# A change to a kernel

A Trainium2 kernel in raw Bass for eight cores. Each change is traced through the code before it is run; then its result is given, and at the end why.

## The inputs

From the reference program:

~~~python
kernel_name = 'mk_seq_preln_d1_jaxref_1024_db268a'
def setup_inputs(seed: int = 0):
    np.random.seed(seed)
    _w = jnp.asarray
    def _L0_attn_setup():
        import jax, jax.numpy as jnp
        import numpy as np
        NUM_HEADS = 1
        LN_EPS = 1e-05
        key = jax.random.key(seed)
        ks = jax.random.split(key, 4)
        B, L, D = (8, 4096, 1024)
        x = jax.random.normal(ks[0], (B, L, D), dtype=jnp.float32)
        qkv_w = jax.random.normal(ks[1], (3 * D, D), dtype=jnp.float32) * np.float32(np.sqrt(1.0 / D))
        qkv_b = jnp.zeros((3 * D,), dtype=jnp.float32)
        proj_w = jax.random.normal(ks[2], (D, D), dtype=jnp.float32) * np.float32(np.sqrt(1.0 / D))
        proj_b = jnp.zeros((D,), dtype=jnp.float32)
        return {'x': x, 'norm_w': jnp.ones((D,), dtype=jnp.float32), 'norm_b': jnp.zeros((D,), dtype=jnp.float32), 'qkv_w': qkv_w, 'qkv_b': qkv_b, 'proj_w': proj_w, 'proj_b': proj_b}
    _L0_attn_in = _L0_attn_setup()
    def _L0_ffn_setup():
        import jax, jax.numpy as jnp
        import numpy as np
        MANT_BITS = 8
        _PWL_X = jnp.linspace(-4.0, 4.0, 33, dtype=jnp.float32)
        _PWL_Y = 0.5 * _PWL_X * (1.0 + jax.lax.erf(_PWL_X / jnp.sqrt(jnp.float32(2.0))))
        def float2fix(x, mantissa_bits):
            s = jnp.float32(2.0 ** mantissa_bits)
            q = jnp.round(x * s) / s
            return x + jax.lax.stop_gradient(q - x)
        def pwlin_gelu_basic(x, mantissa_bits_in, mantissa_bits_out):
            xq = float2fix(x, mantissa_bits_in)
            y = jnp.interp(xq, _PWL_X, _PWL_Y)
            y = jnp.where(xq > 4.0, xq, jnp.where(xq < -4.0, jnp.float32(0.0), y))
            return float2fix(y, mantissa_bits_out)
        key = jax.random.key(seed)
        k_x, k_w1, k_b1, k_w2, k_b2 = jax.random.split(key, 5)
        dim, ff_dim = (1024, 4096)
        B, S = (32, 512)
        sc1 = 1.0 / np.sqrt(dim)
        sc2 = 1.0 / np.sqrt(ff_dim)
        return {'x': jax.random.normal(k_x, (B, S, dim), dtype=jnp.float32), 'w1': jax.random.uniform(k_w1, (dim, ff_dim), jnp.float32, -sc1, sc1), 'b1': jax.random.uniform(k_b1, (ff_dim,), jnp.float32, -sc1, sc1), 'w2': jax.random.uniform(k_w2, (ff_dim, dim), jnp.float32, -sc2, sc2), 'b2': jax.random.uniform(k_b2, (dim,), jnp.float32, -sc2, sc2)}
    _L0_ffn_in = _L0_ffn_setup()
    _d = {
        "L0_attn_x": _L0_attn_in["x"],
        "L0_attn_norm_w": _L0_attn_in["norm_w"],
        "L0_attn_norm_b": _L0_attn_in["norm_b"],
        "L0_attn_qkv_w": _L0_attn_in["qkv_w"],
        "L0_attn_qkv_b": _L0_attn_in["qkv_b"],
        "L0_attn_proj_w": _L0_attn_in["proj_w"],
        "L0_attn_proj_b": _L0_attn_in["proj_b"],
        "L0_ffn_w1": _L0_ffn_in["w1"],
        "L0_ffn_b1": _L0_ffn_in["b1"],
        "L0_ffn_w2": _L0_ffn_in["w2"],
        "L0_ffn_b2": _L0_ffn_in["b2"],
    }
    _x0 = _d["L0_attn_x"]
    _d["L0_attn_x"] = jax.random.normal(jax.random.fold_in(jax.random.key(seed), 1), (16, 2048, 1024), dtype=_x0.dtype)
    del _x0
    return _d
~~~

## The kernel

This version passes the check below. Parts that the changes do not touch are left out, as marked.

~~~python
import contextlib
import numpy as np
import ml_dtypes
import concourse.bass as bass
import concourse.mybir as mybir
from concourse.bass_utils import run_bass_kernel_spmd
F32 = mybir.dt.float32
BF16 = mybir.dt.bfloat16
I32 = mybir.dt.int32
AF = mybir.ActivationFunctionType
ALU = mybir.AluOpType
AX = mybir.AxisListType
T = 4096
TB = 2048
NB = 16
D = 1024
FF = 4096
NF = 32
# ... lines 19 to 24 stand in the diff
CAP = 229344
OFF_Z = BASE
OFF_WQ = OFF_Z + 32768
OFF_WK = OFF_WQ + 16384
OFF_P = OFF_WK + 16384
OFF_GW = OFF_P + 16384
OFF_WV = OFF_GW + 16384
OFF_TM = OFF_WV + 16384
OFF_ZT = OFF_TM + 16384
OFF_N = OFF_ZT + 32768
OFF_EZ = OFF_N + 16384
OFF_RING = OFF_EZ + 4096
OFF_RB = OFF_RING + 6 * 4096
OFF_NW = OFF_RB + 4096
OFF_ROWS = OFF_NW + 4096
OFF_BVR = OFF_ROWS + 4096
OFF_SMALL = OFF_BVR + 2048
DTB = {F32: 4, BF16: 2, I32: 4}
LO = [0, 1, 2, 3]
HI = [4, 5, 6, 7]
XB = [LO, HI]
YB = [HI, LO]
G_GROUPS = [(0, 512, 1024, 0, 0), (1, 640, 1024, 1, 0), (7, 896, 1024, 1, 384), (2, 768, 1024, 2, 0),
# ... lines 48 to 53 left out
TR_PLACE = {7: (1, 0), 6: (2, 0), 5: (3, 0), 4: (0, 0), 3: (0, 512), 2: (3, 640), 1: (2, 768)}
RING_UNITS = ([("T", 0, k) for k in range(8)] + [("X", 1, t) for t in range(16)]
              + [("T", 0, 8), ("O", 0, 0), ("O", 0, 1), ("T", 0, 9), ("O", 0, 2)]
              + [unit for i in range(6) for unit in (("O", 0, 3 + i), ("T", 0, 10 + i))]
              + [("O", 0, m) for m in range(9, 16)]
              + [("T", 1, k) for k in range(16)] + [("O", 1, m) for m in range(16)])
# ... lines 60 to 66 stand in the diff
    def din(name, shape, dtype=F32):
        return nc.dram_tensor(name, shape, dtype, kind="ExternalInput").ap()
    xs = din("xs", [T, D])
# ... lines 70 to 90 left out
    with contextlib.ExitStack() as stack:
        E = stack.enter_context
        def sb(name, shape, dtype, off):
            need = DTB[dtype]
            for s_ in shape[1:]:
                need *= s_
            assert off + need <= CAP, (name, off, need)
            return nc.alloc_sbuf_tensor_at(name, list(shape), dtype, offset=off)
# ... lines 99 to 104 left out
        wv = sb("wv", [128, 8, 1024], BF16, OFF_WV)
        t1m = sb("t1m", [128, 8, 1024], BF16, OFF_TM)
        mm_ = sb("mm_", [128, 8, 1024], BF16, OFF_TM)
# ... lines 108 to 124 left out
        bvr = sb("bvr", [128, 8, 32], BF16, OFF_BVR)
        mrow = [sb(f"mrow{i}", [128, 1024], F32, off)
                for i, off in enumerate((OFF_N + 8192, OFF_ROWS, OFF_NW, OFF_N + 8192))]
        w1 = sb("w1", [128, 32, 1024], BF16, OFF_Z)
        w2 = [sb(f"w2{'ab'[h]}", [128, 32, 512], BF16, OFF_P + 32768 * h) for h in range(2)]
        yt = sb("yt", [128, 8, 4, 4, 128], BF16, OFF_ZT)
        z2cm = [sb("z2cmA", [128, 8, 512], BF16, OFF_NW), sb("z2cmB", [128, 8, 512], BF16, OFF_RING)]
        ub = sb("ub", [128, 512], I32, OFF_RING + 8192)
        xh = [sb(f"xh{i}", [128, 512], F32, OFF_RING + 12288 + 2048 * i) for i in range(NX)]
        kb = [sb(f"kb{i}", [128, 512], I32, OFF_N + 2048 * i) for i in range(3)]
        rb_off = [OFF_N + 14336, OFF_BVR, OFF_EZ, OFF_EZ + 2048, OFF_RING + 10240]
        rbits = [sb(f"rbits{i}", [128, 512], I32, rb_off[i]) for i in range(5)]
        ga_off = [OFF_N + 6144, OFF_N + 8192, OFF_RING + 20480]
# ... lines 138 to 143 stand in the diff
            for s_ in shape[1:]:
                need *= s_
            off = small_next[0]
            small_next[0] = off + (need + 31) // 32 * 32
            return sb(name, shape, dtype, off)
# ... lines 149 to 153 left out
        nwc, nbc, bvc, b1c = cols[:, 0:8], cols[:, 8:16], cols[:, 16:24], cols[:, 24:56]
# ... lines 155 to 180 left out
        c025 = small("c025", [128, 1])
        ones = small("ones", [128, 1])
        warm = small("warm", [128, 1])
        pf = E(nc.psum_tensor("pf", [128, 4096], F32))
        def bank(i, n=512, off=0):
# ... lines 186 to 192 stand in the diff
                 "v_max", "v_mb", "v_bv", "v_bvs", "v_bvr", "v_rc", "v_m", "v_n", "v_rb",
                 "v_x1", "v_bn2", "v_st2", "v_sr2", "v_bits", "v_ar", "v_d", "v_mul", "v_h", "v_u", "v_o",
                 "a_sd", "a_z", "a_sdx", "a_tr", "a_t1", "a_exp", "a_w", "a_m", "a_n", "a_tl", "a_sd2",
                 "a_z2", "a_k", "a_g", "a_i",
                 "g_acc", "g_ms", "g_nms2", "g_zt", "g_rb", "g_d", "g_b2"]
        S = {n: E(nc.semaphore(n)) for n in names}
        d_ring = [E(nc.semaphore(f"d_ring{i}")) for i in range(6)]
        d_x1st = [E(nc.semaphore(f"d_x1st{i}")) for i in range(4)]
        d_z2st = [E(nc.semaphore(f"d_z2st{i}")) for i in range(2)]
        d_z2cm = [E(nc.semaphore(f"d_z2cm{i}")) for i in range(2)]
# ... lines 203 to 210 left out
        d_w1 = [E(nc.semaphore(f"d_w1{i}")) for i in range(8)]
# ... lines 212 to 214 left out
        def sync_program(s):
# ... lines 216 to 223 left out
            def load(u):
                if u >= 6:
                    wait_slot(u)
                kind, b, i = RING_UNITS[u]
                if kind == "T":
                    src = xt_h[b][128 * (i % 8):128 * (i % 8 + 1), 1024 * (i // 8):1024 * (i // 8 + 1)]
                else:
                    src = x_tile(16 * b + i)
                s.dma_start(out=ring[u % 6][:], in_=src).then_inc(d_ring[u % 6], 16)
# ... lines 233 to 240 left out
            def load_bias_rows():
                s.dma_start(out=bqk[0:2, :], in_=bq2_h).then_inc(S["d_rows"], 16)
                s.dma_start(out=bqk[32:34, :], in_=bk2_h).then_inc(S["d_rows"], 16)
            def load_z2cm(c, js=range(8)):
                for j in js:
                    s.dma_start(out=z2cm[c % 2][:, j, :],
                                in_=z2scr[512 * c:512 * (c + 1), 128 * j:128 * (j + 1)],
                                transpose=True).then_inc(d_z2cm[c % 2], 16)
# ... lines 249 to 251 left out
            s.dma_start(out=xin[0][:, 512:1024], in_=xs[0:128, 512:1024]).then_inc(S["d_half"], 16)
            for t in range(1, 16):
                s.dma_start(out=xin[t][:], in_=x_tile(t)).then_inc(d_xin[t], 16)
            s.dma_start(out=nwb[:], in_=nwb_h).then_inc(S["d_nwb"], 16)
            for dst, src in ((ident[:], ident_h), (cols[:], cols_h), (c2[:], c2_h)):
                s.dma_start(out=dst, in_=src).then_inc(S["d_const"], 16)
            s.wait_ge(d_wv[0], 32)
            s.dma_start(out=nbb[:], in_=nbb_h).then_inc(S["d_nbb"], 16)
            load_bias_rows()
            store_means(0)
            s.dma_start(out=rbb[:, 256:512], in_=pbg_h).then_inc(S["d_pb"], 16)
# ... lines 263 to 265 left out
            s.wait_ge(S["pe_s"], 8)
# ... lines 267 to 269 left out
            def store_z2(g):
                s.wait_ge(S["a_z2"], g + 1)
                s.dma_start(out=z2scr[128 * g:128 * (g + 1), :], in_=z2b[g % 2][:]).then_inc(d_z2st[g % 2], 16)
            def out_stores(b):
                u = UNIT["T", 0, 8] + 6 if b == 0 else UNIT["O", 1, 6]
                for m in range(16):
                    g = 16 * b + m
                    last = min(UNIT["O", b, min(m + 1, 15)] + 6, UNIT["O", b, 15])
                    while u <= last:
                        load(u)
# ... lines 280 to 285 stand in the diff
                        store_z2(g - 1)
                store_z2(16 * b + 15)
            out_stores(0)
            s.wait_ge(S["pe_out"], 16)
# ... lines 290 to 292 left out
            for u in range(UNIT["T", 1, 0], UNIT["T", 1, 6]):
                load(u)
            load_mean_row(1, 1)
# ... lines 296 to 302 stand in the diff
            s.wait_ge(d_z2st[1], 128)
# ... lines 304 to 309 stand in the diff
            s.wait_ge(S["a_tl"], 32)
            for i in range(4):
                s.wait_ge(d_x1st[i], 128)
            for i in range(2):
                s.wait_ge(d_z2st[i], 256)
# ... lines 315 to 324 left out
            for n in range(64):
                c, k = n // 8, n % 8
                if k == 0 and c < 6:
                    s.wait_ge(S["pe_h"], 32 * (c + 1))
# ... lines 329 to 335 left out
        def tensor_program(t):
# ... lines 337 to 341 left out
            def transposes(b, j):
                if j == 7 or b == 1:
                    t.wait_ge(S["d_const"], 48)
# ... lines 345 to 426 left out
            def m_stage(b):
                t.wait_ge(S["a_exp"], 8 * b + 6)
                for qt in range(8):
# ... lines 430 to 432 left out
                    for i in range(4):
                        mm = t.matmul(bank(XB[b][i]), wsm[:, qt, 128 * (i // 2):128 * (i // 2 + 1)],
                                      pw[:, qt, 512 * (i % 2):512 * (i % 2 + 1)], start=(qt == 0), stop=(qt == 7))
                        if qt == 7:
                            mm.then_inc(S["pe_m"], 1)
                for i in range(4, 16):
                    if i >= 8:
                        wait_m(b, i - 8)
                    kt, h = i // 2, i % 2
                    bk = (XB[b] + YB[b])[i % 8]
                    for qt in range(8):
                        mm = t.matmul(bank(bk), wsm[:, qt, 128 * kt:128 * (kt + 1)],
                                      pw[:, qt, 512 * h:512 * (h + 1)], start=(qt == 0), stop=(qt == 7))
                    mm.then_inc(S["pe_m"], 1)
            def wait_n_slot(b, s):
# ... lines 448 to 457 stand in the diff
                    if b == 0 and kt % 4 == 0:
                        t.wait_ge(d_wv[kt // 4], 32)
# ... lines 460 to 489 stand in the diff
                if m >= 2:
                    t.wait_ge(S["v_x1"], g - 1)
# ... lines 492 to 497 stand in the diff
                    for h in range(2):
                        mm = t.matmul(bank(pair + h), zt[:, d, 128 * m:128 * (m + 1)],
                                      nn[:, d, 512 * h:512 * (h + 1)], start=(d == 0), stop=(d == 7))
                mm.then_inc(S["pe_out"], 1)
            t.wait_ge(S["v_set"], 1)
            for c in range(16):
# ... lines 504 to 506 left out
                for idx in G_ORDER[:11]:
                    mm = g_mm(0, idx, c, start=(c == 0 and G_GROUPS[idx][4] == 0), stop=(c == 15))
                    if c == 15:
                        mm.then_inc(S["pe_g"], 1)
            t.wait_ge(S["v_g"], 1)
            for c in range(16):
                mm = g_mm(0, 11, c, start=(c == 0), stop=(c == 15))
            mm.then_inc(S["pe_g"], 1)
# ... lines 515 to 536 left out
            col_sums(0, XB[0][3])
            for i in range(12, 16):
                t1_tile(0, i)
# ... lines 540 to 546 stand in the diff
                elif k == 5:
                    t.wait_ge(S["v_sc"], 2)
# ... lines 549 to 551 left out
                for idx in G_SLOTS[k]:
                    for c in range(16):
                        if k == 0:
                            t.wait_ge(S["a_z"], 16 + c + 1)
                        mm = g_mm(1, idx, c, start=(c == 0), stop=(c == 15))
                    mm.then_inc(S["pe_g"], 1)
# ... lines 558 to 575 left out
                t1_tile(1, i)
            t.wait_ge(S["v_x1"], 16)
# ... lines 578 to 607 stand in the diff
                    if ft == 0 and c >= 1:
                        t.wait_ge(S["v_u"], 8 * (c - 1) + tt + 1)
                    elif ft == 0 and tt == 0:
                        t.wait_ge(S["v_x1"], 32)
                    mm = t.matmul(bank(tt), y_tile(c, ft, tt), w2[0][:, ft, :], start=(ft == 0), stop=(ft == 31))
                    if ft == 31:
                        mm.then_inc(S["pe_o"], 1)
            def second_half(c, tt, r):
                if r == 0:
# ... lines 617 to 620 left out
                    else:
                        t.wait_ge(S["a_k"], 31 + tt)
                if c == 0 and tt == 0 and r == 0:
                    t.wait_ge(S["d_w2b"], 128)
                if tt == 0:
                    t.wait_ge(S["a_i"], 32 * c + 24 + r + 1)
                for q in range(4):
                    mm = t.matmul(bank(HALF1_BANKS[tt % 2]), y_tile(c, 8 * q + r, tt), w2[1][:, 8 * q + r, :],
# ... lines 629 to 636 stand in the diff
                            first_half(0, 2 * ft - 32)
                            first_half(0, 2 * ft - 31)
                        elif ft >= 8:
                            first_half(0, ft - 8 if ft < 24 else ft - LAG)
                    elif ft < LAG:
                        second_half(c - 1, 0, ft)
                        first_half(c - 1, 32 - LAG + ft)
                    elif ft < 10:
                        for grp in (2 * ft - LAG, 2 * ft - LAG + 1):
# ... lines 646 to 663 left out
        def vector_program(v):
# ... lines 665 to 751 left out
            def softmax_tile(b, qt, between):
                n = 8 * b + qt
                pair = score_pair(b, qt)
                v.wait_ge(S["pe_s"], n + 1)
# ... lines 756 to 763 left out
            def bias_v(j):
                v.wait_ge(d_wv[j // 4], 32)
                if j == 0:
                    v.wait_ge(S["d_nbb"], 16)
# ... lines 768 to 771 left out
            def bias_v_rows():
# ... lines 773 to 775 left out
                for j in range(8):
                    v.tensor_scalar(out=bvr[:, j, :], in0=ident[:, 0:32], scalar1=0.0, scalar2=bvs[:, j:j + 1],
                                    op0=ALU.mult, op1=ALU.add).then_inc(S["v_bvr"], 1)
            def m_evict(b, i):
                v.wait_ge(S["pe_m"], 16 * b + i + 1)
# ... lines 781 to 797 stand in the diff
                g = 16 * b + m
                pair = YB[b][2 * (m % 2)]
                v.wait_ge(S["pe_out"], g + 1)
                v.wait_ge(S["g_rb"], g + 1)
                v.scalar_tensor_tensor(out=xo[g % 4][:], in0=pf[:, 512 * pair:512 * pair + 1024],
# ... lines 803 to 818 left out
            def out_stage(b):
                for m in range(16):
                    if b == 0:
                        for k in OUT0_SLOTS.get(m, []):
                            v.wait_ge(S["pe_g"], 12 + G_SLOTS[k][-1] + 1)
                            for idx in G_SLOTS[k]:
                                gram_evict(1, idx)
                        if m == 0:
                            columns(1, 0)
                            mean_evict(1)
                    x1_tile(b, m)
                    if m >= 1:
                        x1_scale(16 * b + m - 1)
                    x1_stats(16 * b + m)
                x1_scale(16 * b + 15)
# ... lines 834 to 889 left out
            out_stage(0)
            for i in range(1, 16, 2):
                t1_evict(1, i)
            bias_rows(1)
            for qt in range(8):
# ... lines 895 to 938 stand in the diff
                    v.wait_ge(S["pe_o"], 4 * c + tt + 1)
                elif c == 7 and tt < 2:
# ... lines 941 to 948 left out
                v.tensor_tensor(out=ub[:], in0=bank(6 + tt % 2 if h else tt),
                                in1=b2b[:, 512 * h:512 * (h + 1)], op=ALU.add).then_inc(S["v_u"], 1)
                v.wait_ge(S["v_u"], n + 1)
                v.wait_ge(d_xh[n % NX], 16 * (n // NX + 1))
# ... lines 953 to 968 stand in the diff
                    if c >= 2 and ft == 0:
                        out_half(8 * (c - 2) + 7)
                    elif c >= 1 and ft in out_steps:
                        out_half(8 * (c - 1) + out_steps[ft])
                    elif n == 255:
# ... lines 974 to 976 left out
        def scalar_program(a):
            a.wait_ge(S["v_set"], 1)
            a.activation(out=warm[:], in_=ceps[:], func=AF.Sqrt)
            def std(g):
                a.wait_ge(S["v_st"], g + 1)
                a.activation(out=sd[:, g:g + 1], in_=mv[:, g, 1:2], func=AF.Sqrt, bias=ceps2[:],
                             scale=float(1.0 + EPS)).then_inc(S["a_sd"], 1)
            def normalise(g):
# ... lines 985 to 996 left out
                a.activation(out=Z[:, g % 16, cs], in_=src[:, cs], func=AF.Identity, bias=nms[:, g:g + 1],
                             scale=sr[:, g:g + 1]).then_inc(S["a_z"], 1)
            def std_residual(b):
                o = slice(16 * b, 16 * (b + 1))
                a.wait_ge(S["v_st"], 16 * (b + 1))
                a.activation(out=sdx[:, o], in_=mv[:, o, 1], func=AF.Sqrt, bias=ceps[:],
                             scale=1.0).then_inc(S["a_sdx"], 1)
            def mirror(b, j):
                bk, off = TR_PLACE[j]
                a.wait_ge(S["pe_tr"], 7 * b + 8 - j)
                a.activation(out=gm[:, j, 0:128 * j], in_=bank16(bk)[:, off:off + 128 * j], func=AF.Copy,
                             scale=1.0).then_inc(S["a_tr"], 1)
            def t1_evict(b, i):
# ... lines 1010 to 1014 left out
                a.activation(out=t1m[:, d, 512 * h:512 * (h + 1)], in_=bank(YB[b][3 - i % 4]), func=AF.Copy,
                             scale=1.0).then_inc(S["a_t1"], 1)
            def weights(b, qt):
                n = 8 * b + qt
                a.wait_ge(S["v_rc"], n + 1)
                a.activation(out=wsm[:, qt, :], in_=eb[n % 2][:], func=AF.Copy,
                             scale=rc[:, n:n + 1]).then_inc(S["a_w"], 1)
            def exponentials(b):
                if b == 0:
                    a.wait_ge(S["pe_sum"], 1)
                else:
                    a.wait_ge(d_z2st[0], 128)
                    a.wait_ge(d_z2st[1], 128)
                for qt in range(8):
# ... lines 1029 to 1033 left out
                    a.activation(out=eb[n % 2][:], in_=pf[:, 512 * pair:512 * pair + 1024], func=AF.Exp,
                                 bias=mxb[:, n:n + 1], scale=SCALE,
# ... lines 1036 to 1038 left out
                weights(b, 7)
            def m_evict(b, i):
                a.wait_ge(S["pe_m"], 16 * b + i + 1)
# ... lines 1042 to 1055 stand in the diff
                for q in range(4):
                    a.dma_start(out=rbscr[b:b + 1, 256 * q:256 * (q + 1)],
                                in_=rbb[32 * q:32 * q + 1, 0:256]).then_inc(S["d_rbst"], 16)
            def spread_row(b):
                a.wait_ge(S["d_rbst"], 64 * (b + 1))
                a.dma_start(out=rbb[:], in_=rbscr[b].partition_broadcast(128)).then_inc(S["d_rbb"], 16)
            def residual(b, m):
                g = 16 * b + m
                u = UNIT["O", b, m]
                landed(a, u)
                if m == 0:
                    a.wait_ge(S["pe_n"], 16 * (b + 1))
                    a.wait_ge(S["v_a12"], b + 1)
                    a.wait_ge(S["pe_rb"], b + 1)
# ... lines 1070 to 1072 left out
                a.activation(out=xo[g % 4][:], in_=ring[u % 6][:], func=AF.Identity, bias=A2[:, g:g + 1],
                             scale=A1[:, g:g + 1]).then_inc(S["a_tl"], 1)
            def std2(g):
                a.wait_ge(S["v_st2"], g + 1)
                a.activation(out=sd2[:, g:g + 1], in_=mv2[:, g, 1:2], func=AF.Sqrt, bias=ceps[:],
                             scale=1.0).then_inc(S["a_sd2"], 1)
            def normalise2(b, g):
# ... lines 1080 to 1084 left out
                if m >= 2:
                    a.wait_ge(d_z2st[g % 2], 128 * b + 16 * (m // 2))
                a.activation(out=z2b[g % 2][:], in_=xo[g % 4][:], func=AF.Identity, bias=nms2[:, g:g + 1],
                             scale=sr2[:, g:g + 1]).then_inc(S["a_z2"], 1)
            def hidden(n):
# ... lines 1090 to 1115 stand in the diff
                residual(b, 1)
                for m in range(16):
                    if b == 0 and m == 11:
                        for j in (7, 6, 5, 4):
                            mirror(1, j)
                    if b == 0 and m == 13:
                        for j in (3, 2, 1):
                            mirror(1, j)
                    if m + 2 < 16:
                        residual(b, m + 2)
# ... lines 1126 to 1132 stand in the diff
            std(1)
            normalise(1)
# ... lines 1135 to 1164 left out
            out_stage(0)
            t1_evict(1, 0)
            normalise2(0, 15)
            for i in range(2, 16, 2):
                t1_evict(1, i)
# ... lines 1170 to 1191 stand in the diff
                if b == 1:
                    g_.wait_ge(S["a_w"], 8)
# ... lines 1194 to 1217 left out
            def centre(b, k):
                u = UNIT["T", b, k]
                h, j = k // 8, k % 8
                if j == 0:
                    g_.wait_ge(d_mrow[2 * b + h], 16)
                    if b == 1:
                        g_.wait_ge(S["pe_out"], 8 * (h + 1))
# ... lines 1225 to 1237 left out
            def load_w1(i):
                g_.dma_start(out=pair(w1, i), in_=w1_h[i]).then_inc(d_w1[i // 2], 16)
            def load_w2a(k):
                g_.dma_start(out=w2[0][:, 4 * k:4 * k + 4, :].rearrange("p a b -> p (a b)"),
                             in_=w2_h[0, k]).then_inc(d_w2a[k], 16)
# ... lines 1243 to 1270 left out
            g_.wait_ge(S["d_rbb"], 16)
# ... lines 1272 to 1281 left out
            g_.wait_ge(S["pe_g"], 24)
            for k in range(16):
# ... lines 1284 to 1295 stand in the diff
            add_row(1, 2)
            for m in range(1, 17):
                scale_tile(15 + m)
                if m + 2 < 16:
                    add_row(1, m + 2)
            for i in range(2):
# ... lines 1302 to 1308 stand in the diff
            g_.wait_ge(S["d_b2"], 16)
            g_.tensor_scalar(out=b2b[:], in0=b2b[:], scalar1=256.0, scalar2=None,
                             op0=ALU.mult).then_inc(S["g_b2"], 1)
            for n in range(32, 256):
                g_.wait_ge(S["a_g"], n + 1)
                g_.tensor_tensor(out=gb[n % 3][:], in0=gb[n % 3][:], in1=ga[n % 3][:],
                                 op=ALU.subtract).then_inc(S["g_d"], 1)
        blk = E(nc.Block())
        blk.sync(sync_program)
        blk.tensor(tensor_program)
        blk.vector(vector_program)
# ... lines 1320 to 1323 left out
def kernel(L0_attn_x, L0_attn_norm_w, L0_attn_norm_b, L0_attn_qkv_w, L0_attn_qkv_b,
# ... lines 1325 to 1331 left out
    w1, b1, w2, b2 = f32(L0_ffn_w1), f32(L0_ffn_b1), f32(L0_ffn_w2), f32(L0_ffn_b2)
# ... lines 1333 to 1363 left out
~~~

## The check

Each version is built for the chip and then run in the instruction-level simulator with its race detector on. The run must end, and the outputs must be finite and agree with the reference within bounds. A version can fail by a data race, a semaphore race, a deadlock, NaN or inf, wrong values, a read of memory that it has not written, or a refusal by the build. The simulator fills memory that was never written with NaN and refuses most reads of bytes that still belong to an earlier tile.

## Change 1, to the kernel above

~~~diff
--- before.py
+++ after.py
@@ -19,6 +19,7 @@
 LAG = 5
 N_TOKENS = [[24], [25, 26], [27], [28, 29], [30], [31], [], [], []]
 NX = 4
+NE = 8
 SCALE = float(np.float32(1.0) / np.float32(np.sqrt(np.float32(2048.0))))
 EPS = 1e-5
 BASE = 1152
@@ -60,7 +61,13 @@
 UNIT = {unit: u for u, unit in enumerate(RING_UNITS)}
 def score_pair(b, qt):
     return (XB[b] if qt % 4 < 2 else YB[b])[2 * (qt % 2)]
+def n_bank(b, s):
+    return [4, 5, 6, 7, 2, 3][s % 6] if b == 1 else s % 8
+def n_slot(b, i):
+    return i if i < 8 else i + 2 - b
 def h_bank(n):
+    if n < NE:
+        return n % 2
     return 4 + (n % 4 if n < 32 else n % 2)
 def build_program():
     nc = bass.Bass("TRN2", target_bir_lowering=False, dynamic_dma_scratch_size=1024)
@@ -138,6 +145,19 @@
         gb_off = [OFF_N + 10240, OFF_N + 12288, OFF_RING + 22528]
         ga = [sb(f"ga{i}", [128, 512], F32, ga_off[i]) for i in range(3)]
         gb = [sb(f"gb{i}", [128, 512], F32, gb_off[i]) for i in range(3)]
+        kbe = [sb(f"kbe{i}", [128, 512], I32, OFF_P + 8192 + 2048 * i) for i in range(2)]
+        gae = [sb(f"gae{i}", [128, 512], F32, OFF_P + 12288 + 2048 * i) for i in range(2)]
+        gbe = [sb(f"gbe{i}", [128, 512], F32, OFF_GW + 2048 * i) for i in range(2)]
+        rbe = [sb(f"rbe{i}", [128, 512], I32, OFF_GW + 4096 + 2048 * i) for i in range(2)]
+        ye = sb("ye", [128, NE, 512], BF16, OFF_GW + 8192)
+        def kb_of(n):
+            return kbe[n % 2] if n < NE else kb[(n - NE) % 3]
+        def ga_of(n):
+            return gae[n % 2] if n < NE else ga[(n - NE) % 3]
+        def gb_of(n):
+            return gbe[n % 2] if n < NE else gb[(n - NE) % 3]
+        def rbits_of(n):
+            return rbe[n % 2] if n < NE else rbits[(n - NE) % 5]
         small_next = [OFF_SMALL]
         def small(name, shape, dtype=F32):
             need = DTB[dtype]
@@ -186,7 +206,7 @@
             return pf[:, 512 * i + off:512 * i + off + n]
         def bank16(i):
             return pf[:, 512 * i:512 * (i + 1)].bitcast(BF16)
-        names = ["d_const", "d_nwb", "d_nbb", "d_rows", "d_pb", "d_rbst", "d_rbb", "d_b2", "d_ms", "d_w2b", "d_half",
+        names = ["d_const", "d_nwb", "d_nbb", "d_rows", "d_pb", "d_rbst", "d_rbb", "d_b2", "d_ms", "d_w2b", "d_half", "d_ye",
                  "pe_g", "pe_mt", "pe_tr", "pe_t1", "pe_sum", "pe_mv", "pe_s", "pe_m", "pe_n", "pe_rb", "pe_out",
                  "pe_h", "pe_y", "pe_o",
                  "v_set", "v_z", "v_mt", "v_bn", "v_st", "v_sr", "v_nms", "v_ap", "v_a12", "v_g", "v_t1", "v_sc", "v_col", "v_rows",
@@ -280,6 +300,11 @@
                         u += 1
                     if b == 0 and m == 8:
                         store_means(1)
+                    if b == 1 and m == 11:
+                        s.wait_ge(S["pe_out"], 24)
+                        s.wait_ge(S["a_i"], NE)
+                        s.dma_start(out=yt[:, :, 0, :, :].rearrange("p r t k -> p r (t k)"), in_=ye[:]
+                                    ).then_inc(S["d_ye"], 16)
                     s.wait_ge(S["v_x1"], g + 1)
                     s.dma_start(out=x1scr[128 * g:128 * (g + 1), :], in_=xo[g % 4][:]).then_inc(d_x1st[g % 4], 16)
                     if m >= 1:
@@ -296,7 +321,7 @@
             s.wait_ge(S["g_rb"], 16)
             s.wait_ge(S["v_x1"], 16)
             s.dma_start(out=rbb[:, 256:512], in_=pbg_h).then_inc(S["d_pb"], 16)
-            for u in range(UNIT["T", 1, 6], UNIT["O", 1, 6]):
+            for u in range(UNIT["T", 1, 6], UNIT["O", 1, 0]):
                 load(u)
             s.wait_ge(S["g_zt"], 24)
             s.wait_ge(d_z2st[0], 128)
@@ -304,6 +329,8 @@
             load_z2cm(0, range(4))
             s.wait_ge(S["pe_s"], 16)
             load_z2cm(0, range(4, 8))
+            for u in range(UNIT["O", 1, 0], UNIT["O", 1, 6]):
+                load(u)
             out_stores(1)
             s.wait_ge(S["g_rb"], 32)
             s.dma_start(out=b2b[:], in_=b2b_h).then_inc(S["d_b2"], 16)
@@ -448,10 +475,42 @@
                 if s == 8:
                     t.wait_ge(S["v_rb"], b + 1)
                 else:
-                    j = s if s < 8 else s - 2
+                    j = s if s < 8 else s - 2 + b
                     t.wait_ge(S["v_n"] if j % 2 else S["a_n"], 8 * b + j // 2 + 1)
-            def n_stage(b):
-                ring_banks = XB[b] + YB[b]
+            def w1_col(ft, j):
+                o = 512 * (j % 2) + 128 * (ft % 4)
+                return slice(o, o + 128)
+            def ffn1(c, ft):
+                n = 32 * c + ft
+                if n >= 34:
+                    t.wait_ge(S["a_k"], n - 1)
+                elif n >= NE + 4:
+                    t.wait_ge(S["a_k"], n - 3)
+                elif 2 <= n < NE:
+                    t.wait_ge(S["a_k"], n - 1)
+                if c == 0 and ft % 4 == 0:
+                    t.wait_ge(d_w1[ft // 4], 32)
+                for j in range(8):
+                    mm = t.matmul(bank(h_bank(n)), w1[:, 4 * (ft // 4) + j // 2, w1_col(ft, j)],
+                                  z2cm[c % 2][:, j, :], start=(j == 0), stop=(j == 7))
+                mm.then_inc(S["pe_h"], 1)
+            def n_tile(b, s):
+                if s == 8:
+                    t.wait_ge(S["v_bvr"], 8)
+                    for kt in range(8):
+                        for q in range(4):
+                            o = 512 * n_bank(b, s) if b == 1 else 512 * XB[b][0]
+                            mm = t.matmul(pf[32 * q:32 * q + 32, o:o + 256], bvr[:, kt, :],
+                                          mm_[:, kt, 256 * q:256 * (q + 1)], start=(kt == 0), stop=(kt == 7))
+                    mm.then_inc(S["pe_rb"], 1)
+                else:
+                    i = s if s < 8 else s - 2 + b
+                    d, h = i // 2, i % 2
+                    for kt in range(8):
+                        mm = t.matmul(bank(n_bank(b, s)), wv[:, kt, 128 * d:128 * (d + 1)],
+                                      mm_[:, kt, 512 * h:512 * (h + 1)], start=(kt == 0), stop=(kt == 7))
+                    mm.then_inc(S["pe_n"], 1)
+            def n_first(b):
                 for i in range(8, 12):
                     wait_m(b, i)
                 for kt in range(8):
@@ -460,30 +519,28 @@
                     wait_m(b, 2 * kt)
                     wait_m(b, 2 * kt + 1)
                     for i in range(4):
-                        mm = t.matmul(bank(ring_banks[i]), wv[:, kt, 128 * (i // 2):128 * (i // 2 + 1)],
+                        mm = t.matmul(bank(n_bank(b, i)), wv[:, kt, 128 * (i // 2):128 * (i // 2 + 1)],
                                       mm_[:, kt, 512 * (i % 2):512 * (i % 2 + 1)], start=(kt == 0), stop=(kt == 7))
                         if kt == 7:
                             mm.then_inc(S["pe_n"], 1)
+            def n_stage_0():
+                n_first(0)
                 for s in range(4, 18):
                     if s == 9:
                         continue
                     if s >= 8:
-                        wait_n_slot(b, 1 if s == 17 else s - 8)
-                    bk = ring_banks[s % 8]
-                    if s == 8:
-                        t.wait_ge(S["v_bvr"], 8)
-                        for kt in range(8):
-                            for q in range(4):
-                                mm = t.matmul(pf[32 * q:32 * q + 32, 512 * bk:512 * bk + 256], bvr[:, kt, :],
-                                              mm_[:, kt, 256 * q:256 * (q + 1)], start=(kt == 0), stop=(kt == 7))
-                        mm.then_inc(S["pe_rb"], 1)
-                    else:
-                        i = s if s < 8 else s - 2
-                        d, h = i // 2, i % 2
-                        for kt in range(8):
-                            mm = t.matmul(bank(bk), wv[:, kt, 128 * d:128 * (d + 1)],
-                                          mm_[:, kt, 512 * h:512 * (h + 1)], start=(kt == 0), stop=(kt == 7))
-                        mm.then_inc(S["pe_n"], 1)
+                        wait_n_slot(0, 1 if s == 17 else s - 8)
+                    n_tile(0, s)
+            def n_stage_1():
+                n_first(1)
+                for s in range(4, 17):
+                    if s >= 6:
+                        wait_n_slot(1, s - 6)
+                    n_tile(1, s)
+                    if s == 4:
+                        t.wait_ge(d_z2cm[0], 128)
+                    if s < 4 + NE:
+                        ffn1(0, s - 4)
             def out_tile(b, m):
                 g = 16 * b + m
                 pair = YB[b][2 * (m % 2)]
@@ -492,6 +549,8 @@
                 if m % 8 == 0:
                     t.wait_ge(S["g_zt"], g + 8)
                 for d in range(8):
+                    if b == 1 and m == 0 and d == 0:
+                        t.wait_ge(S["a_k"], NE)
                     if m == 0:
                         t.wait_ge(S["a_n"], 8 * b + max(d + 1, 6))
                         t.wait_ge(S["v_n"], 8 * b + max(d + 1, 6))
@@ -540,7 +599,7 @@
             matvecs(0)
             scores(0)
             m_stage(0)
-            n_stage(0)
+            n_stage_0()
             def gram_slot(k):
                 if k < 3:
                     wait_n_slot(0, [10, 11, 17][k])
@@ -578,30 +637,17 @@
             matvecs(1)
             scores(1)
             m_stage(1)
-            n_stage(1)
+            n_stage_1()
             for m in range(16):
                 out_tile(1, m)
-            def w1_col(ft, j):
-                o = 512 * (j % 2) + 128 * (ft % 4)
-                return slice(o, o + 128)
             HALF1_BANKS = [6, 7]
             def y_tile(c, ft, tt):
                 q, r = ft // 8, ft % 8
                 return yt[:, r, q, tt, :] if c % 2 == 0 else yt[:, r, tt, q, :]
-            def ffn1(c, ft):
-                n = 32 * c + ft
-                if n >= 34:
-                    t.wait_ge(S["a_k"], n - 1)
-                elif n >= 4:
-                    t.wait_ge(S["a_k"], n - 3)
-                if c == 0 and ft % 4 == 0:
-                    t.wait_ge(d_w1[ft // 4], 32)
-                for j in range(8):
-                    mm = t.matmul(bank(h_bank(n)), w1[:, 4 * (ft // 4) + j // 2, w1_col(ft, j)],
-                                  z2cm[c % 2][:, j, :], start=(j == 0), stop=(j == 7))
-                mm.then_inc(S["pe_h"], 1)
             def first_half(c, ft):
                 t.wait_ge(S["a_i"], 32 * c + ft + 1)
+                if c == 0 and ft == 0:
+                    t.wait_ge(S["d_ye"], 16)
                 if c == 0 and ft % 4 == 0:
                     t.wait_ge(d_w2a[ft // 4], 16)
                 for tt in range(4):
@@ -629,8 +675,9 @@
                                   start=(r == 0 and q == 0), stop=(r == 7 and q == 3))
                 mm.then_inc(S["pe_y"], 1)
             for c in range(8):
-                t.wait_ge(d_z2cm[c % 2], 128 * (c // 2 + 1))
-                for ft in range(32):
+                if c >= 1:
+                    t.wait_ge(d_z2cm[c % 2], 128 * (c // 2 + 1))
+                for ft in range(NE if c == 0 else 0, 32):
                     ffn1(c, ft)
                     if c == 0:
                         if 24 <= ft < 27:
@@ -781,17 +828,16 @@
                 v.tensor_copy(out=mm_[:, i // 2, 512 * (i % 2):512 * (i % 2 + 1)],
                               in_=bank((XB[b] + YB[b])[i % 8])).then_inc(S["v_m"], 1)
             def n_evict(b, i):
-                s = i if i < 8 else i + 2
                 v.wait_ge(S["pe_n"], 16 * b + i + 1)
                 if i == 1:
                     v.wait_ge(S["g_zt"], 8 if b == 0 else 32)
                 v.tensor_scalar(out=nn[:, i // 2, 512 * (i % 2):512 * (i % 2 + 1)],
-                                in0=bank((XB[b] + YB[b])[s % 8]), scalar1=nwc[:, i // 2:i // 2 + 1],
+                                in0=bank(n_bank(b, n_slot(b, i))), scalar1=nwc[:, i // 2:i // 2 + 1],
                                 scalar2=None, op0=ALU.mult).then_inc(S["v_n"], 1)
             def rb_evict(b):
                 v.wait_ge(S["d_pb"], 16 * (b + 1))
                 v.wait_ge(S["pe_rb"], b + 1)
-                o = 512 * XB[b][0]
+                o = 512 * n_bank(b, 8)
                 v.tensor_tensor(out=rbb[:, 0:256], in0=pf[:, o:o + 256], in1=rbb[:, 256:512],
                                 op=ALU.add).then_inc(S["v_rb"], 1)
             def x1_tile(b, m):
@@ -895,44 +941,61 @@
                 softmax_tile(1, qt, lambda: None)
             for i in range(8):
                 m_evict(1, 2 * i + 1)
-            for i in range(9):
-                if i < 4:
-                    n_evict(1, 2 * i + 1)
-                elif i == 4:
-                    rb_evict(1)
-                else:
-                    n_evict(1, 2 * i - 1)
             v.tensor_scalar(out=b1x[:], in0=b1c, scalar1=256.0, scalar2=None, op0=ALU.mult).then_inc(S["v_set"], 1)
-            out_stage(1)
             def low_bits(n):
                 v.wait_ge(S["a_k"], n + 1)
-                if n >= 5:
+                if n < NE:
+                    if n >= 2:
+                        v.wait_ge(S["a_i"], n - 1)
+                elif n >= NE + 5:
                     v.wait_ge(S["a_i"], n - 4)
-                elif n == 4:
+                elif n == NE + 4:
                     v.wait_ge(S["a_tl"], 32)
-                elif n >= 2:
-                    v.wait_ge(d_z2st[n - 2], 256)
-                v.tensor_scalar(out=rbits[n % 5][:], in0=kb[n % 3][:], scalar1=63, scalar2=None,
+                elif n >= NE + 2:
+                    v.wait_ge(d_z2st[n - NE - 2], 256)
+                v.tensor_scalar(out=rbits_of(n)[:], in0=kb_of(n)[:], scalar1=63, scalar2=None,
                                 op0=ALU.bitwise_and).then_inc(S["v_bits"], 1)
             def high_bits(n):
                 v.wait_ge(S["v_bits"], n + 1)
-                v.tensor_scalar(out=kb[n % 3][:], in0=kb[n % 3][:], scalar1=-64, scalar2=None,
+                v.tensor_scalar(out=kb_of(n)[:], in0=kb_of(n)[:], scalar1=-64, scalar2=None,
                                 op0=ALU.bitwise_and).then_inc(S["v_ar"], 1)
             def difference(n):
                 v.wait_ge(S["a_g"], n + 1)
-                v.tensor_tensor(out=gb[n % 3][:], in0=gb[n % 3][:], in1=ga[n % 3][:],
+                v.tensor_tensor(out=gb_of(n)[:], in0=gb_of(n)[:], in1=ga_of(n)[:],
                                 op=ALU.subtract).then_inc(S["v_d"], 1)
             def weigh(n):
                 if n < 32:
                     v.wait_ge(S["v_d"], n + 1)
                 else:
                     v.wait_ge(S["g_d"], n - 31)
-                v.scalar_tensor_tensor(out=gb[n % 3][:], in0=rbits[n % 5][:], scalar=4.0, in1=gb[n % 3][:],
+                v.scalar_tensor_tensor(out=gb_of(n)[:], in0=rbits_of(n)[:], scalar=4.0, in1=gb_of(n)[:],
                                        op0=ALU.mult, op1=ALU.mult).then_inc(S["v_mul"], 1)
             def interpolate(n):
                 v.wait_ge(S["v_mul"], n + 1)
-                v.scalar_tensor_tensor(out=rbits[n % 5][:], in0=ga[n % 3][:], scalar=256.0, in1=gb[n % 3][:],
+                v.scalar_tensor_tensor(out=rbits_of(n)[:], in0=ga_of(n)[:], scalar=256.0, in1=gb_of(n)[:],
                                        op0=ALU.mult, op1=ALU.add).then_inc(S["v_h"], 1)
+            def early_bits(n):
+                low_bits(n)
+                high_bits(n)
+            def early_values(n):
+                difference(n)
+                weigh(n)
+                interpolate(n)
+            for i in range(2):
+                n_evict(1, 2 * i + 1)
+            for k in range(NE):
+                if k in (2, 4, 6):
+                    n_evict(1, {2: 5, 4: 7, 6: 9}[k])
+                if k == 5:
+                    rb_evict(1)
+                early_bits(k)
+                if k >= 1:
+                    early_values(k - 1)
+            n_evict(1, 11)
+            early_values(NE - 1)
+            n_evict(1, 13)
+            n_evict(1, 15)
+            out_stage(1)
             def out_half(n):
                 c, h, tt = n // 8, (n % 8) // 4, n % 4
                 if h == 0:
@@ -953,16 +1016,16 @@
                 v.scalar_tensor_tensor(out=xh[n % NX][:], in0=ub[:], scalar=float(2.0 ** -8),
                                        in1=xh[n % NX][:], op0=ALU.mult, op1=ALU.add).then_inc(S["v_o"], 1)
             out_steps = {4: 0, 5: 1, 7: 2, 8: 3, 10: 4, 16: 5, 24: 6}
-            for n in range(259):
+            for n in range(NE, 259):
                 if n < 256:
                     low_bits(n)
-                if n >= 3:
+                if n >= NE + 3:
                     weigh(n - 3)
                 if n < 256:
                     high_bits(n)
-                if 2 <= n < 34:
+                if NE + 2 <= n < 34:
                     difference(n - 2)
-                if n >= 3:
+                if n >= NE + 3:
                     interpolate(n - 3)
                 c, ft = n // 32, n % 32
                 if n < 256:
@@ -1042,14 +1105,13 @@
                 a.activation(out=mm_[:, i // 2, 512 * (i % 2):512 * (i % 2 + 1)],
                              in_=bank((XB[b] + YB[b])[i % 8]), func=AF.Copy, scale=1.0).then_inc(S["a_m"], 1)
             def n_evict(b, i):
-                s = i if i < 8 else i + 2
                 a.wait_ge(S["pe_n"], 16 * b + i + 1)
                 if i == 0:
                     a.wait_ge(S["v_bv"], 8)
                     a.wait_ge(S["g_zt"], 8 if b == 0 else 32)
                     a.wait_ge(S["v_rows"], 6 * (b + 1))
                 a.activation(out=nn[:, i // 2, 512 * (i % 2):512 * (i % 2 + 1)],
-                             in_=bank((XB[b] + YB[b])[s % 8]), func=AF.Copy,
+                             in_=bank(n_bank(b, n_slot(b, i))), func=AF.Copy,
                              scale=nwc[:, i // 2:i // 2 + 1]).then_inc(S["a_n"], 1)
             def store_row(b):
                 a.wait_ge(S["v_rb"], b + 1)
@@ -1090,26 +1152,29 @@
                 if n == 0:
                     a.wait_ge(S["v_set"], 2)
                 a.wait_ge(S["pe_h"], n + 1)
-                if n >= 3:
-                    a.wait_ge(S["a_g"], n - 2)
-                a.activation(out=kb[n % 3][:], in_=bank(h_bank(n)), func=AF.Identity,
+                if n >= NE + 3 or 2 <= n < NE:
+                    a.wait_ge(S["a_g"], n - (2 if n >= NE else 1))
+                a.activation(out=kb_of(n)[:], in_=bank(h_bank(n)), func=AF.Identity,
                              bias=b1x[:, n % 32:n % 32 + 1], scale=256.0).then_inc(S["a_k"], 1)
             def gelus(n):
                 a.wait_ge(S["v_ar"], n + 1)
-                if n >= 3:
-                    a.wait_ge(S["v_h"], n - 2)
-                elif n == 2:
+                if n >= NE + 3 or 2 <= n < NE:
+                    a.wait_ge(S["v_h"], n - (2 if n >= NE else 1))
+                elif n == NE + 2:
                     a.wait_ge(S["a_tl"], 32)
-                a.activation(out=ga[n % 3][:], in_=kb[n % 3][:], func=AF.Gelu, scale=float(2.0 ** -8))
-                a.activation(out=gb[n % 3][:], in_=kb[n % 3][:], func=AF.Gelu, bias=c025[:],
+                a.activation(out=ga_of(n)[:], in_=kb_of(n)[:], func=AF.Gelu, scale=float(2.0 ** -8))
+                a.activation(out=gb_of(n)[:], in_=kb_of(n)[:], func=AF.Gelu, bias=c025[:],
                              scale=float(2.0 ** -8)).then_inc(S["a_g"], 1)
             def activations(n):
                 c, q, r = n // 32, n % 32 // 8, n % 8
                 a.wait_ge(S["v_h"], n + 1)
                 if c >= 1:
                     a.wait_ge(S["pe_y"], n - 31)
+                if n < NE:
+                    a.activation(out=ye[:, n, :], in_=rbits_of(n)[:], func=AF.Copy, scale=1.0).then_inc(S["a_i"], 1)
+                    return
                 a.activation(out=yt[:, r, q, :, :] if c % 2 == 0 else yt[:, r, :, q, :],
-                             in_=rbits[n % 5][:].rearrange("p (a b) -> p a b", a=4), func=AF.Copy,
+                             in_=rbits_of(n)[:].rearrange("p (a b) -> p a b", a=4), func=AF.Copy,
                              scale=1.0).then_inc(S["a_i"], 1)
             def out_stage(b):
                 residual(b, 0)
@@ -1126,7 +1191,7 @@
                     if m >= 1:
                         normalise2(b, 16 * b + m - 1)
                     if b == 1 and m == 15:
-                        hidden(0)
+                        hidden(NE)
                     std2(16 * b + m)
             std(0)
             normalise(0)
@@ -1170,22 +1235,34 @@
             exponentials(1)
             for i in range(0, 16, 2):
                 m_evict(1, i)
-            for i in range(0, 16, 2):
+            for i in range(0, 5, 2):
                 n_evict(1, i)
-                if i == 8:
+            for k in range(NE):
+                if k in (2, 5, 7):
+                    n_evict(1, {2: 6, 5: 8, 7: 10}[k])
+                if k >= 2:
+                    activations(k - 2)
+                hidden(k)
+                if k >= 1:
+                    gelus(k - 1)
+                if k == 6:
                     store_row(1)
-                elif i == 12:
-                    spread_row(1)
+            activations(NE - 2)
+            gelus(NE - 1)
+            n_evict(1, 12)
+            spread_row(1)
+            activations(NE - 1)
+            n_evict(1, 14)
             out_stage(1)
-            hidden(1)
+            hidden(NE + 1)
             normalise2(1, 31)
-            gelus(0)
-            for n in range(2, 260):
+            gelus(NE)
+            for n in range(NE + 2, 260):
                 if n < 256:
                     hidden(n)
                 if n < 257:
                     gelus(n - 1)
-                if n >= 4:
+                if n >= NE + 4:
                     activations(n - 4)
         def gpsimd_program(g_):
             def accumulate(b, ks):
@@ -1284,12 +1361,14 @@
                 if k % 2 == 0:
                     load_w1(k // 2)
                 centre(1, k)
+            g_.wait_ge(d_z2cm[0], 128)
             g_.wait_ge(S["pe_mv"], 2)
-            for i in range(8, 12):
+            g_.wait_ge(S["pe_s"], 16)
+            for i in range(8, 16):
                 load_w1(i)
-            g_.wait_ge(S["pe_s"], 16)
-            for i in range(12, 16):
-                load_w1(i)
+            g_.wait_ge(S["pe_m"], 32)
+            for k in range(2):
+                load_w2a(k)
             g_.wait_ge(S["d_rbb"], 32)
             add_row(1, 0)
             add_row(1, 1)
@@ -1302,7 +1381,11 @@
                 g_.wait_ge(d_z2st[i], 256)
             for i in range(4):
                 g_.wait_ge(d_x1st[i], 128)
-            for k in range(8):
+            g_.wait_ge(S["a_i"], NE)
+            for k in range(2, 6):
+                load_w2a(k)
+            g_.wait_ge(S["d_ye"], 16)
+            for k in range(6, 8):
                 load_w2a(k)
             for k in range(8):
                 load_w2b(k)
~~~

### Trace

**Step 1. Hunks in order.**
- Constants: `NE = 8`; `n_bank`, `n_slot`; `h_bank` gives banks 0 and 1 for n < 8.
- Buffers: `kbe`, `gae` in OFF_P's upper half; `gbe`, `rbe`, `ye` in OFF_GW; selectors `kb_of`, `ga_of`, `gb_of`, `rbits_of`, which index late tiles by `(n - NE)`.
- Semaphore `d_ye`.
- Sync: `ye` copied to `yt` at m == 11; O loads of batch 1 moved behind the `z2cm` loads.
- PE: `ffn1` moved up; `n_stage_0`, `n_stage_1`; `a_k` wait in `out_tile`; `d_ye` wait in `first_half`; chunk 0 starts at ft = NE.
- DVE: n evictions interleaved with early GELU tiles; main loop from NE.
- ACT: the same interleaving; `activations` writes `ye` for n < NE.
- GpSimd: the w1 and w2a loads reordered around new waits.

**Step 2. Do the early buffers collide with w2a or yt?** `load_w2a(k)` fills four rows of 512 bf16, 4096 bytes, from OFF_P + 4096k. k = 0, 1 stop at OFF_P + 8192, below `kbe`. k = 2 covers `kbe`, 3 `gae`, 4 `gbe`, 5 `rbe`, 6 and 7 `ye`. The first pair follows `g_.wait_ge(S["pe_m"], 32)`, after the last printed `pw` read; k = 2..5 follow `a_i >= NE`; 6 and 7 follow `d_ye >= 16`. The new buffers end at OFF_GW + 16384 = OFF_WV, so none spills into `wv`. The copy into `yt[:, :, 0]` fills 1024 bytes of each 4096-byte row. Those are `zt` tokens 0..511, read by out tiles m = 0..3; `s.wait_ge(S["pe_out"], 24)` covers m = 0..7. No collision here.

**Step 3. PSUM in batch 1.** `m_stage(1)` leaves tiles 12..15 in banks 0..3. `n_first` waits for all sixteen m evictions before it ends, so `ffn1` may take banks 0 and 1, and s = 4, 5 take 2 and 3. Then s = 6 takes bank 4 behind slot 0; s = 8 (bias row) bank 6 behind slot 2; s = 9 bank 7 behind slot 3; s = 14 bank 6 behind slot 8, which waits on `v_rb`; s = 16 bank 2 behind slot 10. `wait_n_slot(1, 10)` gives j = 9, so `v_n >= 13`, and `n_slot(1, 9)` = 10 agrees. The last tile is i = 15. In batch 0 `n_bank` is s % 8 and `n_slot` adds 2, as before. `ffn1(2)` waits `a_k >= 1`, `ffn1(7)` waits `a_k >= 6`. `out_tile(1, 0)` waits `a_k >= 8` before it overwrites banks 0 and 1. Tiles 8..11 take banks 4..7 after every n eviction that `out_tile` waited for. All banks are ordered.

**Step 4. Do the interleaved loops deadlock?** ACT evicts 0, 2, 4, for which PE needs nothing beyond s = 4. ACT k = 2 evicts 6 (s = 6 needs only slot 0), then `activations(0)` needs `v_h >= 1`; DVE reaches that at its k = 1, after `gelus(0)`, issued at ACT k = 1. Middle trip, ACT k = 5: eviction 8 needs s = 9, behind slot 3, which DVE freed at the start; `hidden(5)` needs `pe_h >= 6`, and `ffn1(5)` needs `a_k >= 4`. Last, k = 7: eviction 10 needs s = 11, behind slot 5, freed at DVE k = 2. DVE's `rb_evict` at k = 5 feeds `store_row(1)` at ACT k = 6 and s = 14. No cycle. Sync's m = 11 wait on `a_i >= 8` lies after ACT's early part, which uses nothing that sync issues later. `z2cm[0]` is issued before those O loads, and O tiles are first needed by `residual(1, 0)`, so moving them blocks nothing.

**Step 5. Late slots on DVE and ACT.** `hidden(8)` writes `kb[0]` in `nn`'s bytes; `pe_h >= 9` comes after all batch 1 out tiles on PE, whose matmuls complete in program order by the Trainium skill's TensorE page. `hidden(11)` reuses `kb[0]` after `a_g >= 9`, so after `gelus(8)`. `low_bits(12)` takes `rbits[4]` behind `a_tl >= 32`; `low_bits(13)` reuses `rbits[0]` behind `a_i >= 9`. `gelus(10)` takes `ga[2]` behind `a_tl >= 32`; `gelus(11)` waits `v_h >= 9`. These agree with one another under `(n - 8) % 3` and `(n - 8) % 5`.

**Step 6. Who else names ga and gb?** From n = 32 the difference moves to GpSimd: DVE's `difference` runs only while n < 34 in the loop, so for tiles up to 31, and `weigh` waits `g_d >= n - 31`. The GpSimd loop lies outside every hunk and still reads
`g_.tensor_tensor(out=gb[n % 3][:], in0=gb[n % 3][:], in1=ga[n % 3][:],`.
Does n % 3 equal (n - 8) % 3? For n = 32: 32 % 3 = 2, 24 % 3 = 0. As 8 is not a multiple of 3, they differ for every n. `gelus(32)` writes `ga[0]`, `gb[0]`; GpSimd then subtracts in `gb[2]`.

**Step 7. What orders GpSimd's write of gb[2]?** Under the new index tile 31 owns slot 2, since 23 % 3 = 2. DVE runs `difference(31)` at loop n = 33, and `weigh(31)` and `interpolate(31)` at n = 34, all on `gb[2]`. GpSimd's n = 32 instruction waits only `a_g >= 33`. `gelus(32)` waits `v_h >= 30`, so only `interpolate(29)` is known done, and `v_ar >= 33`, raised by `high_bits(32)` at DVE n = 32, before `difference(31)`. In the other direction, DVE's wait `g_d >= 1` first appears in `weigh(32)` at n = 35, after all three. Thus GpSimd's read and write of `gb[2]` and DVE's accesses to the same bytes have no order between them. The separate engine streams synchronise only through semaphores, as the Trainium skill's architecture page states.

**Step 8. Further consequences.** `weigh(32)` takes `gb[0]`, from which no one subtracted `ga[0]`, so the slope term of tile 32 uses GELU(x + 0.25) itself rather than the difference. This repeats for every tile from 32 to 255, seven chunks of eight. The values stay finite and would be wrong even if every access happened to be serialised.

**Step 9. Weighing.** Early buffers, banks and loop order close. The GpSimd loop kept the old slot index while `gb_of` and `ga_of` shifted it by 8. The first thing met is the unordered pair on `gb[2]` at n = 32, GpSimd against DVE's tile 31, which the race detector should report before outputs are compared. Wrong values come second, certain but later. The forecast is a data race.

Verdict before the run: it fails with a data race (chance of passing: 2 in 100).

### Result

The version failed with a data race.

~~~text
RaceCondition: Single-core race (core 0)
READ(gb2_122) without proper synchronization with prior op WRITE(gb2_122) which is DVE instruction #654, but this READ is only synchronized with DVE instructions through #650.
Prior Instruction I-9417 : DVE TensorTensor out=[dt.float32@gb2_122_set:[[512, 128], [1, 512]]] in=[dt.float32@gb2_122_set:[[512, 128], [1, 512]], dt.float32@ga2_119_set:[[512, 128], [1, 512]]] op=AluOpType.subtract  update:S[v_d]++1
Current Instruction I-15399 :  PL TensorTensor out=[dt.float32@gb2_122_set:[[512, 128], [1, 512]]] in=[dt.float32@gb2_122_set:[[512, 128], [1, 512]], dt.float32@ga2_119_set:[[512, 128], [1, 512]]] op=AluOpType.subtract  update:S[g_d]++1
~~~

## Trying a fix

Steps 6 and 7 found it: the PL read of `gb2` is GpSimd's subtraction for n = 32 under `n % 3`; DVE #654 is `difference(31)`, four instructions after #650, `interpolate(29)`. A repair gives GpSimd tile n's shifted slots through `gb_of(n)` and `ga_of(n)`.

~~~diff
--- before.py
+++ after.py
@@ -1395,5 +1395,5 @@
             for n in range(32, 256):
                 g_.wait_ge(S["a_g"], n + 1)
-                g_.tensor_tensor(out=gb[n % 3][:], in0=gb[n % 3][:], in1=ga[n % 3][:],
+                g_.tensor_tensor(out=gb_of(n)[:], in0=gb_of(n)[:], in1=ga_of(n)[:],
                                  op=ALU.subtract).then_inc(S["g_d"], 1)
         blk = E(nc.Block())
~~~

At n = 32 GpSimd now uses slot 0, last held by tile 29. `gelus(32)` waits `v_h >= 30` before it writes there, and GpSimd waits `a_g >= 33`; `weigh(32)` waits `g_d >= 1`. The same distances hold for later tiles, and the slope term is right again. No memory or semaphore is added. The remaining risk is a later fault, hidden until now, around left-out loads and output halves. Chance of passing: 86 in 100.

The patched version passed the check.

The run confirms the cure: the race is gone and the outputs agree with the reference; the patched version was not run on a chip. The patch adds no wait and gives up nothing of the change, neither the early tiles nor GpSimd's share from n = 32. No other printed line keeps the old index. The later fault that the forecast feared did not show under the check.

## Why change 1 failed

The rule that decides it: the engines are ordered only through semaphores, as the code and the Trainium skill's architecture page have it, so a wait chosen for tile n protects the slot that tile n uses; an engine that takes another slot for tile n needs an order with that slot's own users, and here it had none with DVE's accesses to `gb[2]` for tile 31. Before the change every user indexed by `n % 3`, so the same GpSimd line was ordered. A chip would be harmed (not run): `gb[2]` could be subtracted twice or read half-updated.

The trace in hindsight. The forecast of the race was right. Steps 6 and 7 decided it and hold.

Step 8 is false in "from which no one subtracted `ga[0]`". GpSimd's n = 33 has 33 % 3 = 0 and subtracts exactly that, with no order against `weigh(32)`, so the value depends on timing. "This repeats for every tile from 32 to 255" falls with it: GpSimd's n + 1 takes the slot of tile n, and only tile 255 has no such instruction. Wrong values were still certain, as step 9 says, but for another reason: `gb[1]` serves the 75 tiles 33, 36, ..., 255 and GpSimd subtracts in it 74 times, so at least one tile would lack its subtraction whatever the timing. For the other tiles wrong values were only possible.

Step 5 rested on a left-out line for "in `nn`'s bytes", step 2 on the left-out allocation of `zt`, and step 3 on the unseen body of `wait_m`. The patched version's pass supports the closings in steps 2 to 5 under the check.

To carry over. When a change shifts the slot index of rotating buffers, search every engine's program for uses of the old index, unchanged loops included, and compare both formulas at the first tile where work passes from one engine to another.
